# A change to a kernel

A Trainium2 kernel in raw Bass. Each change is traced through the code before it is run; then its result is given, and at the end why.

## The inputs

From the reference program:

~~~python
kernel_name = 'mk_flamingo_gated_d1_seqx_r8_191c3a'
~~~

The reference program's inputs, by name, type and shape:

~~~text
x: float32 [64, 128, 128]
ctx_1024: float32 [64, 77, 128]
g_xattn: float32 [1]
g_ffn: float32 [1]
L0_xattn_wq: float32 [128, 128]
L0_xattn_wk: float32 [128, 128]
L0_xattn_wv: float32 [128, 128]
L0_ffn_Wr: float32 [128, 8]
L0_ffn_br: float32 [8]
L0_ffn_W1: float32 [8, 128, 256]
L0_ffn_b1: float32 [8, 256]
L0_ffn_W2: float32 [8, 256, 128]
L0_ffn_b2: float32 [8, 128]
~~~

## The kernel

This version passes the check below. Parts that the changes do not touch are left out, as marked.

~~~python
from contextlib import ExitStack
import concourse.bass as bass
from concourse import mybir
ALU = mybir.AluOpType
ACT = mybir.ActivationFunctionType
AXIS_X = mybir.AxisListType.X
F32 = mybir.dt.float32
BF16 = mybir.dt.bfloat16
U32 = mybir.dt.uint32
EPS = 1e-5
HEAD_ROWS = 32
ATT_LAG = 2
EXPERT_LAG = 7
def upper(ap):
    return ap.bitcast(BF16).rearrange("p (n t) -> p n t", t=2)[:, :, 1]
def due(count):
    return not isinstance(count, int) or count > 0
def flamingo_kernel(nc, x, ctx_t, g_xattn, g_ffn, w_att_t, w_router, b_router, w1, b1, w2, b2, out):
    B, S, D = x.shape
    GROUPS, _, KEYS4 = ctx_t.shape
    NB = B // GROUPS
    KEYS = KEYS4 // NB
    KEYS_E = KEYS + KEYS % 2
    HEADS, DEPTH = 16, D // 16
    PER = 128 // HEAD_ROWS
    HG = HEADS // PER
    E = w_router.shape[1]
    HID = w1.shape[1] // E
    HC = HID // 128
    TOK = NB * S
    VW = 2 * DEPTH + 1
    SCALE = 1.0 / float(DEPTH) ** 0.5
    assert S == 128 and D == 128 and PER * HG == HEADS and E == 2 * NB
    SLOTS = B + EXPERT_LAG + 1
    BODY = 2 * NB
    FIRST = EXPERT_LAG + NB + 1
    LAST = B - NB
    assert (LAST - FIRST) % BODY == 0
    with ExitStack() as stack:
        def sb(name, shape, dt=F32):
            return stack.enter_context(nc.sbuf_tensor(name, shape, dt))
        def sem(name):
            return stack.enter_context(nc.semaphore(name))
# ... lines 44 to 64 left out
        expert_no = sb("expert_no", [128, NB, E])
        x_in = [sb(f"x_in{i}", [128, NB, D]) for i in range(2)]
        ctx_in = [sb(f"ctx_in{i}", [128, NB, KEYS]) for i in range(2)]
        mean_var = sb("mean_var", [128, 2, 2])
        var_eps = sb("var_eps", [128, 2])
        rstd = sb("rstd", [128, 2])
        shift = sb("shift", [128, 2])
        stats1 = sb("stats1", [128, 6])
        xn1 = sb("xn1", [128, D])
        xT1 = sb("xT1", [128, S])
        q_rows = [sb(f"q_rows{i}", [128, HEADS, HEAD_ROWS], BF16) for i in range(2)]
        k_rows = sb("k_rows", [KEYS_E, HEADS, HEAD_ROWS], BF16)
        v_cols = [sb(f"v_cols{i}", [KEYS, HEADS, VW], BF16) for i in range(4)]
        qT = [sb(f"qT{i}", [128, HG, S], BF16) for i in range(2)]
        qmT = sb("qmT", [128, HG, S], BF16)
        kT = [sb(f"kT{i}", [128, HG, PER, KEYS], BF16) for i in range(2)]
        neg_max = sb("neg_max", [128, HEADS])
        probs = [sb(f"probs{i}", [KEYS, PER * S]) for i in range(HG)]
        probs_lo = [sb(f"probs_lo{i}", [KEYS, PER * S], BF16) for i in range(HG)]
        o_sum = sb("o_sum", [128, HEADS, DEPTH])
        o_rden = sb("o_rden", [128, HEADS])
        o_norm = sb("o_norm", [128, HEADS, DEPTH])
        x1 = [sb(f"x1_{i}", [128, NB, D]) for i in range(2)]
        stats2 = sb("stats2", [128, 6])
        xn2 = sb("xn2", [128, D])
        xT2 = [sb(f"xT2_{i}", [128, TOK]) for i in range(2)]
        xT2_rest = [sb(f"xT2_rest{i}", [128, TOK]) for i in range(2)]
        xT2_mid = [sb(f"xT2_mid{i}", [128, TOK], BF16) for i in range(2)]
        xT2_lo = sb("xT2_lo", [128, TOK], BF16)
        logits0 = sb("logits0", [128, NB, E])
        logits = sb("logits", [128, NB, E])
        top8 = sb("top8", [128, NB, 8])
# ... lines 97 to 111 left out
        def bank(name):
            return stack.enter_context(nc.psum_tensor(name, [128, 512], F32))
# ... lines 114 to 116 left out
        y_bank = bank("y")
        o_bank = bank("o")
        bank_a = bank("bank_a")
        bank_b = bank("bank_b")
        W_LOADS = 6
        s_wa = sem("attention_weights_loaded")
# ... lines 123 to 129 left out
        s_zero = sem("k_rows_cleared")
        s_fill = sem("constants_made")
        s_wlo = sem("weights_lo_made")
        s_b2 = sem("b2_split_step")
        s_rstd = sem("rstd_made")
        s_place = sem("gates_placing_step")
        s_gates = sem("gates_made")
        s_mclr = sem("max_rows_cleared")
        s_xlo = sem("xT2_lo_made")
        s_wr = sem("wr_split_step")
        s_st1, s_mv1 = sem("stats1_made"), sem("mean_var1_made")
        s_ve, s_shift = sem("var_eps_made"), sem("shift_made")
        s_qlo, s_klo, s_vlo = sem("q_lo_made"), sem("k_lo_made"), sem("v_lo_made")
        s_kTd = sem("kT_made_by_dve")
        s_max = sem("max_made")
        s_mlo = sem("max_parts_made")
        s_plo = [sem(f"probs_lo_made{h}") for h in range(HG)]
        s_osum, s_orden, s_onorm, s_x1 = sem("o_sum_made"), sem("o_rden_made"), sem("o_norm_made"), sem("x1_made")
        s_st2, s_mv2 = sem("stats2_made"), sem("mean_var2_made")
        s_xrest = sem("xT2_rest_made")
        s_logit0 = sem("logits_summed")
        s_route = sem("routing_step")
        s_gate = sem("gate_step")
        s_acc = sem("expert_added")
        s_tanh = sem("tanh_made")
        s_xn1, s_xn2 = sem("xn1_made"), sem("xn2_made")
        s_xT1 = sem("xT1_made")
        s_qhi, s_khi, s_vhi = sem("q_hi_made"), sem("k_hi_made"), sem("v_hi_made")
        s_qT, s_qmT = sem("qT_made"), sem("qmT_made")
        s_kT = sem("kT_made")
        s_exp = sem("exp_made")
        s_relu = sem("hidden_made")
        s_xT2, s_xmid = sem("xT2_made"), sem("xT2_mid_made")
        s_gexp = sem("gap_exp_made")
        p_xT1, p_q, p_kv, p_qT, p_kT = (sem("pe_" + n) for n in ("xT1", "q", "kv", "qT", "kT"))
        p_max, p_qmT, p_st, p_pv = (sem("pe_" + n) for n in ("max_scores", "qmT", "scores", "values"))
        p_f1, p_f2 = sem("pe_hidden"), sem("pe_expert")
        p_xT2, p_rt = sem("pe_xT2"), sem("pe_router")
        KT_BY_ACT = 2
        ROUTE = 7
        router_out = slice(PER * KEYS, PER * KEYS + NB * 3 * E)
        FILLS_Q0, FILLS_KV, FILLS = 1, 7, 12
        def kt_view(rows):
            return bank_b[:].bitcast(BF16)[rows, 0:HG * 80].rearrange("p (h k) -> p h k", h=HG)[:, :, 0:KEYS]
        def slots(eng, slot):
            for s in range(FIRST):
                slot(s, s, 0)
            with eng.Fori(0, (LAST - FIRST) // BODY) as it:
                for n in range(FIRST, FIRST + BODY):
                    slot(it * BODY + n, n, it)
            for s in range(LAST, SLOTS):
                slot(s, s, 0)
        def active(s, lag):
            return not isinstance(s, int) or 0 <= s - lag < B
        def group_of(n, it, lag):
            return it * (BODY // NB) + (n - lag) // NB
        def group_at(s, n, it, lag):
            if (n - lag) % NB != 0 or not active(s, lag):
                return None
            return group_of(n, it, lag)
        block = stack.enter_context(nc.Block())
        @block.sync
        def _(sp):
            x_g = x.rearrange("(g i) s d -> g s i d", i=NB)
            out_g = out.rearrange("(g i) s d -> g s i d", i=NB)
            ctx_g = ctx_t.rearrange("g d (i k) -> g d i k", i=NB)
            def load(g, par):
                if due(NB * (g - 1)):
                    sp.wait_ge(s_x1, NB * (g - 1))
                sp.dma_start(x_in[par][:], x_g[g]).then_inc(s_x[par], 16)
                if due(NB * (g - 1)):
                    sp.wait_ge(p_kv, NB * (g - 1))
                sp.dma_start(ctx_in[par][:], ctx_g[g]).then_inc(s_ctx[par], 16)
            def store(g):
                sp.wait_ge(s_acc, E * (g + 1))
                sp.dma_start(out_g[g], result[:]).then_inc(s_out, 16)
            load(0, 0)
            sp.dma_start(w_att[:], w_att_t).then_inc(s_wa, 16)
            load(1, 1)
            sp.dma_start(w1_sb[:], w1).then_inc(s_w, 16)
            sp.dma_start(w2_sb[:], w2).then_inc(s_w, 16)
            load(2, 0)
            load(3, 1)
            store(0)
            with sp.Fori(4, GROUPS - 1, 2) as g0:
                load(g0, 0)
                store(g0 - 3)
                load(g0 + 1, 1)
                store(g0 - 2)
            for g in range(GROUPS - 3, GROUPS):
                store(g)
            sp.wait_ge(s_out, 16 * GROUPS)
        @block.tensor
        def _(pe):
            mm = nc.tensor.matmul
            def x1_transpose(b):
                if due(b - 1):
                    pe.wait_ge(s_qmT, b - 1)
                elif due(b):
                    pe.wait_ge(s_qT, b)
                pe.wait_ge(s_xn1, b + 1)
                nc.tensor.transpose(bank_a[:, 0:S], xn1[:], ident[:]).then_inc(p_xT1, 1)
            def project_q(b):
                pe.wait_ge(s_xT1, b + 1)
                mm(bank_a[:, 0:D], xT1[:], wq_sb, start=True, stop=True).then_inc(p_q, 1)
            def project_kv(b, n, it):
                pe.wait_ge(s_ctx[(n // NB) % 2], 16 * (it + n // BODY + 1))
                if due(b):
                    pe.wait_ge(s_kT, b)
                    pe.wait_ge(s_kTd, b)
                mm(bank_b[0:KEYS, 0:2 * D], ctx_in[(n // NB) % 2][:, n % NB, :], wkv_sb,
                   start=True, stop=True).then_inc(p_kv, 1)
            def transpose_q(b, n):
                pe.wait_ge(s_qlo, b + 1)
                if due(b - 1):
                    pe.wait_ge(s_mclr, b - 1)
                view = bank_a[:].bitcast(BF16)
                for h in range(HG):
                    last = nc.tensor.transpose(view[:, h * S:(h + 1) * S],
                                               q_rows[n % 2][:, h * PER:(h + 1) * PER, :], ident_b[:])
                last.then_inc(p_qT, 1)
            def x2_transpose(b, kv_done):
                pe.wait_ge(s_xn2, b + 1)
                if kv_done is not None:
                    pe.wait_ge(s_klo, kv_done)
                    pe.wait_ge(s_vlo, kv_done)
                elif due(b):
                    pe.wait_ge(s_xT2, b)
                    pe.wait_ge(s_kT, B)
                    pe.wait_ge(s_kTd, B)
                nc.tensor.transpose(bank_b[:, 0:S], xn2[:], ident[:]).then_inc(p_xT2, 1)
            def transpose_k(b):
                pe.wait_ge(s_klo, b + 1)
                pe.wait_ge(s_vlo, b + 1)
                if due(b - ATT_LAG):
                    pe.wait_ge(s_xT2, b - ATT_LAG)
                view = bank_b[:].bitcast(BF16)
                for h in range(HG):
                    last = nc.tensor.transpose(view[:, h * 80:h * 80 + KEYS_E],
                                               k_rows[:, h * PER:(h + 1) * PER, :],
                                               ident_b[0:KEYS_E, 0:KEYS_E])
                last.then_inc(p_kT, 1)
            def max_scores(b, n, h):
                pe.wait_ge(s_qT, b + 1)
                pe.wait_ge(s_kT, b + 1)
                pe.wait_ge(s_kTd, b + 1)
                if due(HG * b + h):
                    pe.wait_ge(s_max, HG * b + h)
                mm(max_bank[:, 0:PER * KEYS], qT[n % 2][:, h, :],
                   kT[n % 2][:, h, :, :], start=True, stop=True).then_inc(p_max, 1)
            def transpose_qm(b, n):
                pe.wait_ge(s_mlo, 2 * (b + 1))
                pe.wait_ge(s_qT, min(b + 2, B) if isinstance(b, int) else b + 2)
                view = bank_a[:].bitcast(BF16)
                for h in range(HG):
                    last = nc.tensor.transpose(view[:, h * S:(h + 1) * S],
                                               q_rows[n % 2][:, h * PER:(h + 1) * PER, :], ident_b[:])
                last.then_inc(p_qmT, 1)
            def scores(b, n, h):
                pe.wait_ge(s_qmT, b + 1)
                if due(HG * b + h):
                    pe.wait_ge(s_exp, HG * b + h)
                for j in range(PER):
                    last = mm(score_bank[0:KEYS, j * S:(j + 1) * S], kT[n % 2][:, h, j, :],
                              qmT[:, h, :], start=(j == 0), stop=True, skip_group_check=True)
                last.then_inc(p_st, 1)
            def values(b, n, h):
                if h == 0:
                    if due(b):
                        pe.wait_ge(s_osum, b)
                    if due(b):
                        pe.wait_ge(s_orden, b)
                pe.wait_ge(s_plo[h], b + 1)
                hi = upper(probs[h][:])
                for j in range(PER):
                    head = h * PER + j
                    o = o_bank[:, head * VW:(head + 1) * VW]
                    v = v_cols[n % 4][:, head, :]
                    mm(o, hi[:, j * S:(j + 1) * S], v, start=(head == 0), stop=False,
                       skip_group_check=True)
                    last = mm(o, probs_lo[h][:, j * S:(j + 1) * S], v, start=False, stop=True,
                              skip_group_check=True)
                last.then_inc(p_pv, 1)
            def route(g, s, par):
                pe.wait_ge(s_xlo, NB * (g + 1))
                pe.wait_ge(s_xmid, NB * (g + 1))
                pe.wait_ge(s_wr, 6)
                if active(s, 1):
                    pe.wait_ge(s_max, HG * (s - 1) + 1)
                else:
                    pe.wait_ge(s_max, HG * B)
                if due(g):
                    pe.wait_ge(s_logit0, g)
                pe.wait_ge(s_xT2, NB * (g + 1))
                hi = upper(xT2[par][:])
                for i in range(NB):
                    cut = slice(i * S, (i + 1) * S)
                    o = max_bank[:, router_out][:, i * 3 * E:(i + 1) * 3 * E]
                    mm(o, hi[:, cut], wr3[:], start=(i == 0), stop=False, skip_group_check=True)
                    mm(o, xT2_mid[par][:, cut], wr3[:], start=False, stop=False, skip_group_check=True)
                    last = mm(o, xT2_lo[:, cut], wr3[:], start=False, stop=True, skip_group_check=True)
                last.then_inc(p_rt, 1)
            def hidden_part(t, m, par, g):
                if m == 0:
# ... lines 334 to 339 left out
                o = hidden_bank[m % 2][:]
                w_hi = upper(w1_sb[:])
                mm(o, w_hi[:, cut], upper(xT2[par][:]), start=True, stop=False)
                mm(o, w1_lo[:, cut], upper(xT2[par][:]), start=False, stop=False)
                if m == 0:
                    pe.wait_ge(s_xmid, NB * (g + 1))
                mm(o, w_hi[:, cut], xT2_mid[par][:], start=False, stop=True).then_inc(p_f1, 1)
            def expert_out(e, m, tokens):
                if tokens[0] == 0:
# ... lines 349 to 351 left out
                    if isinstance(e, int) and e == 0:
                        pe.wait_ge(s_b2, 5)
                        pe.wait_ge(s_fill, FILLS)
                    bias = b2_split[:, None, m * D:(m + 1) * D].to_broadcast([96, NB, D])
                    mm(y_bank[:], ones_b[:], bias, start=True, stop=False, skip_group_check=True)
                for i in tokens:
                    cut = slice(i * S, (i + 1) * S)
                    for c in range(HC):
                        k = (HC * m + c) % 4
                        w = slice((HC * m + c) * D, (HC * m + c + 1) * D)
                        last = mm(y_bank[:, cut], hidden[k][:, cut], w2_sb[:, w], start=False,
                                  stop=(c == HC - 1), skip_group_check=True)
                if tokens[-1] == NB - 1:
                    last.then_inc(p_f2, 1)
            def slot(s, n, it):
                a, b, c = active(s, 0), active(s, 1), active(s, ATT_LAG)
# ... lines 368 to 374 left out
                def h_part(k):
                    if f:
                        hidden_part(4 * u + k, 2 * m0 + k, par, group_of(n, it, EXPERT_LAG))
                def y_part(which, tokens):
                    if (prev if which < 0 else f):
                        expert_out(2 * u + which, (m0 + which) % E, tokens)
# ... lines 381 to 431 left out
        def _(act):
            copy = nc.scalar.copy
            def exp_scores(b, n, h):
                act.wait_ge(p_st, HG * b + h + 1)
                if due(HG * (b - 1) + h + 1):
                    act.wait_ge(p_pv, HG * (b - 1) + h + 1)
                nc.scalar.activation(probs[h][:], score_bank[0:KEYS, 0:PER * S], ACT.Exp,
                                     scale=SCALE).then_inc(s_exp, 1)
            def norm(xn, x_rows, col, made, s):
                act.wait_ge(s_shift, s + 2)
                nc.scalar.activation(xn[:], x_rows, ACT.Identity, bias=shift[:, col:col + 1],
                                     scale=rstd[:, col:col + 1]).then_inc(made, 1)
            def norm1(s, n):
                if due(s + 1):
                    act.wait_ge(p_xT1, s + 1)
                norm(xn1, x_in[((n + 1) // NB) % 2][:, (n + 1) % NB, :], 0, s_xn1, s)
            def norm2(s, x_par, x_i):
                if due(s - 3):
                    act.wait_ge(p_xT2, s - 3)
                norm(xn2, x1[x_par][:, x_i, :], 1, s_xn2, s)
            def relu(u, m0, k):
                t, e, m = 4 * u + k, 2 * u + k // HC, m0 + k
                act.wait_ge(p_f1, t + 1)
                if due(e - 1):
                    act.wait_ge(p_f2, e - 1)
                nc.scalar.activation(hidden[m % 4][:], hidden_bank[m % 2][:], ACT.Relu,
                                     bias=b1_sb[:, m:m + 1]).then_inc(s_relu, 1)
            def slot(s, n, it):
# ... lines 460 to 466 left out
                if n == 4:
                    act.wait_ge(s_b2, 2)
                    act.wait_ge(s_fill, FILLS)
                    copy(b2_split[0:1, :], upper(b2_rows[0:1, :])).then_inc(s_b2, 1)
                    copy(b2_split[32:33, :], upper(b2_rest[32:33, :])).then_inc(s_b2, 1)
                    copy(b2_split[64:65, :], b2_rest2[64:65, :]).then_inc(s_b2, 1)
                if f:
                    relu(u, m0, 0)
                if a:
                    act.wait_ge(p_xT1, s + 1)
                    if due(s):
                        act.wait_ge(p_q, s)
                    copy(xT1[:], bank_a[:, 0:S]).then_inc(s_xT1, 1)
                if f:
                    relu(u, m0, 1)
                if c:
                    exp_scores(s - 2, n, 0)
                if a:
# ... lines 485 to 487 left out
                    if n == 0:
                        act.wait_ge(s_fill, FILLS_Q0)
                    if n == 1:
                        act.wait_ge(s_fill, FILLS)
                    q = bank_a[:, 0:D].rearrange("p (h d) -> p h d", h=HEADS)
                    copy(q_rows[n % 2][:, :, 0:2 * DEPTH].rearrange("p h (t d) -> p h t d", t=2),
                         q.unsqueeze(2).to_broadcast([128, HEADS, 2, DEPTH])).then_inc(s_qhi, 1)
                if c:
                    exp_scores(s - 2, n, 1)
                if a:
                    act.wait_ge(p_kv, s + 1)
                    if due(s):
                        act.wait_ge(p_kT, s)
                    if n == 0:
                        act.wait_ge(s_fill, FILLS_KV)
                    k = bank_b[0:KEYS, 0:D].rearrange("p (h d) -> p h d", h=HEADS)
                    k_out = k_rows[0:KEYS, :, 0:4 * DEPTH].rearrange("p h (t d) -> p h t d", t=4)
                    copy(k_out[:, :, 0:4:2, :][:, :, 0:2, :],
                         k.unsqueeze(2).to_broadcast([KEYS, HEADS, 2, DEPTH])).then_inc(s_khi, 1)
                    if due(HG * (s - 3)):
                        act.wait_ge(p_pv, HG * (s - 3))
                    v = bank_b[0:KEYS, D:2 * D].rearrange("p (h d) -> p h d", h=HEADS)
                    copy(v_cols[n % 4][:, :, 0:DEPTH], v).then_inc(s_vhi, 1)
                if c:
                    exp_scores(s - 2, n, 2)
                if f:
                    relu(u, m0, 2)
                if c:
                    exp_scores(s - 2, n, 3)
                if o:
                    norm2(s, x_par, x_i)
                if f:
                    relu(u, m0, 3)
                if gr is not None:
                    act.wait_ge(s_route, ROUTE * gr + 3)
                    nc.scalar.activation(gap_exp[:], top_gap[:], ACT.Exp).then_inc(s_gexp, 1)
                if a:
                    act.wait_ge(p_qT, s + 1)
                    if due(HG * (s - 1)):
                        act.wait_ge(p_max, HG * (s - 1))
                    copy(qT[n % 2][:].rearrange("p h s -> p (h s)"),
                         bank_a[:].bitcast(BF16)[:, 0:HG * S]).then_inc(s_qT, 1)
                if o:
                    act.wait_ge(p_xT2, s - 2)
                    copy(xT2[x_par][:, x_i * S:(x_i + 1) * S], bank_b[:, 0:S]).then_inc(s_xT2, 1)
                if active(s + 1, 0):
                    norm1(s, n)
                if active(s, 1):
                    act.wait_ge(p_qmT, s)
                    if due(HG * (s - 1)):
                        act.wait_ge(p_st, HG * (s - 1))
                    copy(qmT[:].rearrange("p h s -> p (h s)"),
                         bank_a[:].bitcast(BF16)[:, 0:HG * S]).then_inc(s_qmT, 1)
                if a:
# ... lines 542 to 544 left out
                    for j in range(KT_BY_ACT):
                        r = slice(HEAD_ROWS * j, HEAD_ROWS * (j + 1))
                        last = copy(kT[n % 2][r, :, j, :], kt_view(r))
                    last.then_inc(s_kT, 1)
                if o:
                    act.wait_ge(s_xrest, s - 2)
                    copy(xT2_mid[x_par][:, x_i * S:(x_i + 1) * S],
                         xT2_rest[x_par][:, x_i * S:(x_i + 1) * S]).then_inc(s_xmid, 1)
            act.dma_start(gates_in[:, 0:1], g_xattn.partition_broadcast(128)).then_inc(s_gin, 16)
# ... lines 554 to 563 left out
        def _(dve):
            V = nc.vector
            def norm1_stats(b, n, loads):
                dve.wait_ge(s_x[(n // NB) % 2], 16 * loads)
                if due(b):
                    dve.wait_ge(s_mv1, b)
                V.bn_stats(stats1[:], x_in[(n // NB) % 2][:, n % NB, :]).then_inc(s_st1, 1)
            def norm_columns(s):
                return slice(0 if active(s + 1, 0) else 1, 2 if active(s, ATT_LAG + 1) else 1)
            def norm_var(s):
                if active(s + 1, 0):
                    dve.wait_ge(s_mv1, s + 2)
                if active(s, ATT_LAG + 1):
                    dve.wait_ge(s_mv2, s - ATT_LAG)
                if due(s + 1):
                    dve.wait_ge(s_rstd, s + 1)
                cols = norm_columns(s)
                V.tensor_scalar_add(var_eps[:, cols], mean_var[:, cols, 1], EPS).then_inc(s_ve, 1)
            def norm_shift(s):
                dve.wait_ge(s_rstd, s + 2)
                cols = norm_columns(s)
                V.scalar_tensor_tensor(out=shift[:, cols], in0=mean_var[:, cols, 0], scalar=-1.0,
                                       in1=rstd[:, cols], op0=ALU.mult, op1=ALU.mult).then_inc(s_shift, 1)
            def head_max(b, h):
                dve.wait_ge(p_max, HG * b + h + 1)
                if h == 0:
                    if due(b):
                        dve.wait_ge(s_mlo, 2 * b)
                V.tensor_reduce(neg_max[:, h * PER:(h + 1) * PER],
                                max_bank[:, 0:PER * KEYS].rearrange("p (j k) -> p j k", j=PER),
                                AXIS_X, ALU.max, negate=True).then_inc(s_max, 1)
            def add_expert(e, m, par, g):
                dve.wait_ge(p_f2, e + 1)
# ... lines 597 to 604 left out
                for i in range(NB):
                    last = V.scalar_tensor_tensor(
                        out=dst[:, i, :], in0=y_bank[:, i * D:(i + 1) * D], scalar=gates[par][:, i, m:m + 1],
                        in1=src[:, i, :], op0=ALU.mult, op1=ALU.add)
                last.then_inc(s_acc, 1)
            def logits_sum(g, s):
                r0 = ROUTE * g
                dve.wait_ge(p_rt, g + 1)
                if active(s, 1):
                    dve.wait_ge(p_max, HG * (s - 1) + 2)
                if due(r0):
                    dve.wait_ge(s_route, r0)
                V.tensor_reduce(logits0[:], max_bank[:, router_out].rearrange(
                    "p (i t e) -> p i e t", i=NB, t=3), AXIS_X, ALU.add).then_inc(s_logit0, 1)
            def logits_bias(g):
                dve.wait_ge(s_logit0, g + 1)
                if due(g):
                    dve.wait_ge(s_gates, g)
                V.tensor_tensor(logits[:], logits0[:], br_sb[:, None, :].to_broadcast([128, NB, E]),
                                ALU.add).then_inc(s_route, 1)
            def route_max(g):
                for i in range(NB):
                    last = V.max(top8[:, i, :], logits[:, i, :])
                last.then_inc(s_route, 1)
            def route_gap(g):
                dve.wait_ge(s_route, ROUTE * g + 2)
                if due(g):
                    dve.wait_ge(s_gexp, g)
                V.tensor_tensor(top_gap[:], top8[:, :, 1], top8[:, :, 0],
                                ALU.subtract).then_inc(s_route, 1)
            def route_index(g):
                for i in range(NB):
                    last = V.max_index(top8_at[:, i, :], top8[:, i, :], logits[:, i, :])
                last.then_inc(s_route, 1)
            def route_masks(g):
                dve.wait_ge(s_route, ROUTE * g + 5)
                V.tensor_tensor(first[:], expert_no[:], top8_at[:, :, 0:1].to_broadcast([128, NB, E]),
                                ALU.is_equal)
                V.tensor_tensor(second[:], expert_no[:], top8_at[:, :, 1:2].to_broadcast([128, NB, E]),
                                ALU.is_equal).then_inc(s_route, 1)
            def gate_sum(g):
                dve.wait_ge(s_gexp, g + 1)
                V.tensor_scalar_add(gap_one[:], gap_exp[:], 1.0).then_inc(s_route, 1)
            def gate_inverse(g):
                dve.wait_ge(s_route, ROUTE * g + 4)
                V.reciprocal(gap_inv[:], gap_one[:]).then_inc(s_route, 1)
            def gate_first(g):
                dve.wait_ge(s_route, ROUTE * g + 6)
                dve.wait_ge(s_tanh, 1)
                V.tensor_scalar(gate1[:], gap_inv[:], tanh_g[:, 1:2], None, ALU.mult).then_inc(s_gate, 1)
            def gate_second(g):
                dve.wait_ge(s_gate, 2 * g + 1)
                V.tensor_tensor(gate2[:], gate1[:], gap_exp[:], ALU.mult).then_inc(s_gate, 1)
            def split_experts(part):
                half = slice(part * (E * HID // 2), (part + 1) * (E * HID // 2))
                if part == 0:
                    dve.wait_ge(s_w, 16 * W_LOADS)
                V.tensor_tensor(w1_lo[:, half], w1_sb[:, half], upper(w1_sb[:])[:, half], ALU.subtract).then_inc(s_wlo, 1)
            def split_router():
                dve.wait_ge(s_w, 16 * W_LOADS)
                V.tensor_tensor(wr_rest[:], wr_sb[:], upper(wr_sb[:]), ALU.subtract).then_inc(s_wr, 1)
                V.tensor_copy(wr3[:, 0, :], upper(wr_sb[:])).then_inc(s_wr, 1)
                dve.wait_ge(s_wr, 2)
                V.tensor_tensor(wr_rest2[:], wr_rest[:], upper(wr_rest[:]), ALU.subtract).then_inc(s_wr, 1)
                V.tensor_copy(wr3[:, 1, :], upper(wr_rest[:])).then_inc(s_wr, 1)
                dve.wait_ge(s_wr, 4)
                V.tensor_copy(wr3[:, 2, :], wr_rest2[:]).then_inc(s_wr, 2)
            def slot(s, n, it):
# ... lines 673 to 679 left out
                o = active(s, ATT_LAG + 1)
                ob, on = s - ATT_LAG - 1, n - ATT_LAG - 1
                o_par = (on // NB) % 2
                if 3 <= n < 5:
                    split_experts(n - 3)
                if n == 4:
                    split_router()
                if n == 0:
                    dve.wait_ge(s_fill, FILLS)
                if loop or 1 <= u <= B:
                    add_expert(2 * u - 2, (m0 - 2) % E, ((n - 1 - EXPERT_LAG) // NB) % 2,
                               group_of(n, it, EXPERT_LAG + 1))
                if o:
                    dve.wait_ge(p_pv, HG * (ob + 1))
                    if due(ob):
                        dve.wait_ge(s_onorm, ob)
                    heads = o_bank[:, 0:HEADS * VW].rearrange("p (h v) -> p h v", h=HEADS)
                    V.tensor_reduce(o_sum[:], heads[:, :, 0:2 * DEPTH].rearrange("p h (t d) -> p h d t", t=2),
                                    AXIS_X, ALU.add).then_inc(s_osum, 1)
                    V.reciprocal(o_rden[:], heads[:, :, 2 * DEPTH]).then_inc(s_orden, 1)
                ahead = loop or s + 1 < B
                if ahead:
                    norm1_stats(s + 1, n + 1, it + (n + 1) // BODY + 1)
                if o:
                    dve.wait_ge(s_osum, ob + 1)
                    dve.wait_ge(s_orden, ob + 1)
                    if due(ob):
                        dve.wait_ge(s_x1, ob)
                    V.tensor_tensor(o_norm[:], o_sum[:], o_rden[:].unsqueeze(2).to_broadcast(
                        [128, HEADS, DEPTH]), ALU.mult).then_inc(s_onorm, 1)
                if b:
                    head_max(s - 1, 0)
                if o:
                    dve.wait_ge(s_onorm, ob + 1)
                    dve.wait_ge(s_tanh, 1)
                    if on % NB == 0:
                        if due(E * group_of(n, it, ATT_LAG + 1) - 2 * E + 1):
                            dve.wait_ge(s_acc, E * group_of(n, it, ATT_LAG + 1) - 2 * E + 1)
                    V.scalar_tensor_tensor(out=x1[o_par][:, on % NB, :],
                                           in0=o_norm[:].rearrange("p h d -> p (h d)"),
                                           scalar=tanh_g[:, 0:1], in1=x_in[o_par][:, on % NB, :],
                                           op0=ALU.mult, op1=ALU.add).then_inc(s_x1, 1)
                if o:
                    dve.wait_ge(s_x1, ob + 1)
                    if due(ob):
                        dve.wait_ge(s_mv2, ob)
                    V.bn_stats(stats2[:], x1[o_par][:, on % NB, :]).then_inc(s_st2, 1)
                if gr is not None:
# ... lines 728 to 735 left out
                if o:
                    dve.wait_ge(s_st2, ob + 1)
                if (ahead or o) and due(s + 1):
                    dve.wait_ge(s_shift, s + 1)
                if a:
                    dve.wait_ge(s_qhi, s + 1)
                    V.tensor_tensor(q_rows[n % 2][:, :, 2 * DEPTH:3 * DEPTH],
                                    bank_a[:, 0:D].rearrange("p (h d) -> p h d", h=HEADS),
                                    q_rows[n % 2][:, :, 0:DEPTH], ALU.subtract).then_inc(s_qlo, 1)
                if ahead:
                    V.bn_aggr(mean_var[:, 0, :], stats1[:]).then_inc(s_mv1, 1)
# ... lines 747 to 753 left out
                    route_max(gr)
                if (ahead or o) and gr is not None:
                    norm_shift(s)
                if loop or 1 <= u <= B:
                    add_expert(2 * u - 1, (m0 - 1) % E, ((n - 1 - EXPERT_LAG) // NB) % 2,
                               group_of(n, it, EXPERT_LAG + 1))
                if gr is not None:
                    route_gap(gr)
                if (ahead or o) and gr is None:
                    norm_shift(s)
                if a:
                    dve.wait_ge(s_khi, s + 1)
                    dve.wait_ge(s_vhi, s + 1)
                    V.tensor_tensor(k_rows[0:KEYS, :, DEPTH:2 * DEPTH],
                                    bank_b[0:KEYS, 0:D].rearrange("p (h d) -> p h d", h=HEADS),
                                    k_rows[0:KEYS, :, 0:DEPTH], ALU.subtract).then_inc(s_klo, 1)
                if a:
                    V.tensor_tensor(v_cols[n % 4][:, :, DEPTH:2 * DEPTH],
                                    bank_b[0:KEYS, D:2 * D].rearrange("p (h d) -> p h d", h=HEADS),
                                    v_cols[n % 4][:, :, 0:DEPTH], ALU.subtract).then_inc(s_vlo, 1)
                bb, q = s - 1, q_rows[(n - 1) % 2]
                if b:
                    head_max(s - 1, 3)
                if b:
                    dve.wait_ge(s_max, HG * (bb + 1))
                    V.tensor_copy(q[:, :, 3 * DEPTH], upper(neg_max[:])).then_inc(s_mlo, 1)
                    V.tensor_tensor(q[:, :, 3 * DEPTH + 1], neg_max[:], upper(neg_max[:]),
                                    ALU.subtract).then_inc(s_mlo, 1)
                if gr is not None:
                    gate_sum(gr)
                    route_index(gr)
                    gate_inverse(gr)
# ... lines 786 to 788 left out
                if o:
                    cols = slice((on % NB) * S, (on % NB + 1) * S)
                    dve.wait_ge(s_xT2, ob + 1)
                    V.tensor_tensor(xT2_rest[o_par][:, cols], xT2[o_par][:, cols],
                                    upper(xT2[o_par][:])[:, cols], ALU.subtract).then_inc(s_xrest, 1)
                if a:
                    dve.wait_ge(p_kT, s + 1)
                    if due(HG * (s - 1)):
                        dve.wait_ge(p_st, HG * (s - 1))
                    for j in range(KT_BY_ACT, PER):
                        r = slice(HEAD_ROWS * j, HEAD_ROWS * (j + 1))
                        last = V.tensor_copy(kT[n % 2][r, :, j, :], kt_view(r))
                    last.then_inc(s_kTd, 1)
            norm1_stats(0, 0, 1)
            dve.wait_ge(s_st1, 1)
            V.bn_aggr(mean_var[:, 0, :], stats1[:]).then_inc(s_mv1, 1)
            norm_var(-1)
            norm_shift(-1)
            slots(dve, slot)
        @block.gpsimd
        def _(pool):
            G = nc.gpsimd
            def probs_low(b, h):
                pool.wait_ge(s_exp, HG * b + h + 1)
                if due(HG * (b - 1) + h + 1):
                    pool.wait_ge(p_pv, HG * (b - 1) + h + 1)
                G.tensor_tensor(probs_lo[h][:], probs[h][:], upper(probs[h][:]),
                                ALU.subtract).then_inc(s_plo[h], 1)
            def slot(s, n, it):
                c, f = active(s, ATT_LAG), active(s, EXPERT_LAG)
                u = s - EXPERT_LAG
                m0 = 2 * ((n - EXPERT_LAG) % NB)
                x_par, x_i = ((n - 4) // NB) % 2, (n - 4) % NB
                gr = group_at(s, n, it, EXPERT_LAG)
                if n == 2:
                    split_b2()
                if n == 3:
                    split_b2_again()
                if c and due(s - 1):
                    pool.wait_ge(p_qmT, s - 1)
                if active(s, ATT_LAG + 2):
                    pool.wait_ge(s_xmid, s - 3)
                    if x_i == 0:
                        if due(group_of(n, it, ATT_LAG + 2)):
                            pool.wait_ge(p_rt, group_of(n, it, ATT_LAG + 2))
                    cut = slice(x_i * S, (x_i + 1) * S)
                    G.tensor_tensor(xT2_lo[:, cut], xT2_rest[x_par][:, cut], xT2_mid[x_par][:, cut],
                                    ALU.subtract).then_inc(s_xlo, 1)
                if c:
                    G.memset(q_rows[n % 2][:, :, 3 * DEPTH:3 * DEPTH + 2], 0.0).then_inc(s_mclr, 1)
                    probs_low(s - 2, 0)
                norm_rstd(s)
                if c:
                    probs_low(s - 2, 1)
                    probs_low(s - 2, 2)
                    probs_low(s - 2, 3)
                if gr is not None:
                    place_gates(gr, (n - EXPERT_LAG) // NB % 2)
            def place_gates(g, par):
                pool.wait_ge(s_route, ROUTE * g + 7)
                pool.wait_ge(s_gate, 2 * g + 2)
                G.tensor_tensor(first_g[:], first[:], gate1[:].unsqueeze(2).to_broadcast([128, NB, E]),
                                ALU.mult).then_inc(s_place, 1)
                G.tensor_tensor(second_g[:], second[:], gate2[:].unsqueeze(2).to_broadcast([128, NB, E]),
                                ALU.mult).then_inc(s_place, 1)
                pool.wait_ge(s_place, 2 * (g + 1))
                if due(g - 1):
                    pool.wait_ge(s_acc, E * (g - 1))
                G.tensor_tensor(gates[par][:], first_g[:], second_g[:], ALU.add).then_inc(s_gates, 1)
            def split_b2():
                pool.wait_ge(s_w, 16 * W_LOADS)
                G.tensor_tensor(b2_rest[:], b2_rows[:], upper(b2_rows[:]), ALU.subtract).then_inc(s_b2, 1)
            def split_b2_again():
                pool.wait_ge(s_b2, 1)
                G.tensor_tensor(b2_rest2[:], b2_rest[:], upper(b2_rest[:]), ALU.subtract).then_inc(s_b2, 1)
            def norm_rstd(s):
                if active(s + 1, 0) or active(s, ATT_LAG + 1):
                    pool.wait_ge(s_ve, s + 2)
                    if due(s + 1):
                        pool.wait_ge(s_shift, s + 1)
                        pool.wait_ge(s_xn1, min(s + 1, B) if isinstance(s, int) else s + 1)
                    if due(s - ATT_LAG - 1):
                        pool.wait_ge(s_xn2, s - ATT_LAG - 1)
                    cols = slice(0 if active(s + 1, 0) else 1, 2 if active(s, ATT_LAG + 1) else 1)
                    G.tensor_tensor(rstd[:, cols], var_eps[:, cols], power[:, cols], ALU.pow).then_inc(s_rstd, 1)
            G.memset(power[:], -0.5).then_inc(s_power, 1)
            G.memset(ident[:], 0.0).then_inc(s_ident0, 1)
            G.memset(ident_b[:], 0.0).then_inc(s_ident0, 1)
            pool.wait_ge(s_ident0, 2)
            for t in (ident, ident_b):
                G.affine_select(out=t[:], in_=t[:], compare_op=ALU.not_equal, fill=1.0, base=0,
                                pattern=[[-1, 128]], channel_multiplier=1).then_inc(s_ident, 1)
            pool.wait_ge(s_power, 1)
            norm_rstd(-1)
            G.memset(q_rows[0][:], 0.0).then_inc(s_fill, 1)
            G.memset(k_rows[:], 0.0).then_inc(s_zero, 1)
            pool.wait_ge(s_zero, 1)
            G.memset(k_rows[:, :, 3 * DEPTH:3 * DEPTH + 2], 1.0).then_inc(s_fill, 1)
            for t in v_cols:
                G.memset(t[:, :, 2 * DEPTH:VW], 1.0).then_inc(s_fill, 1)
            for t in (kT[0], q_rows[1], kT[1]):
                G.memset(t[:], 0.0).then_inc(s_fill, 1)
            G.memset(ones_b[:], 1.0).then_inc(s_fill, 1)
            G.iota(expert_no[:], pattern=[[0, NB], [1, E]], base=0, channel_multiplier=0,
                   allow_small_or_imprecise_dtypes=True).then_inc(s_fill, 1)
            G.memset(b2_split[:], 0.0).then_inc(s_fill, 1)
            slots(pool, slot)
def kernel(x, ctx_1024, g_xattn, g_ffn, L0_xattn_wq, L0_xattn_wk, L0_xattn_wv, L0_ffn_Wr, L0_ffn_br,
           L0_ffn_W1, L0_ffn_b1, L0_ffn_W2, L0_ffn_b2):
    import numpy as np
    import concourse.bacc as bacc
    from concourse.bass_utils import run_bass_kernel_spmd
    x = np.asarray(x)
    ctx = np.asarray(ctx_1024)
    B, K, D = ctx.shape
    E, _, H = np.asarray(L0_ffn_W1).shape
# ... lines 905 to 916 left out
    arrays = {k: np.ascontiguousarray(v) for k, v in arrays.items()}
    nc = bacc.Bacc("TRN2", target_bir_lowering=False, num_devices=1)
    aps = [nc.dram_tensor(k, v.shape, mybir.dt.from_np(v.dtype), kind="ExternalInput").ap()
           for k, v in arrays.items()]
    out = nc.dram_tensor("out", x.shape, F32, kind="ExternalOutput").ap()
# ... lines 922 to 925 left out
~~~

## The check

Each version is built for the chip and then run in the instruction-level simulator with its race detector on. The run must end, and the outputs must be finite and agree with the reference within bounds. A version can fail by a data race, a semaphore race, a deadlock, NaN or inf, wrong values, a read of memory that it has not written, or a refusal by the build. The simulator fills memory that was never written with NaN and refuses most reads of bytes that still belong to an earlier tile. The race detector takes semaphore waits and drains, with what follows from them, as order. Queue order serves between TensorE's matmuls and transposes, except in the row-tile case below; on another engine it does not order a compute instruction's write after an earlier compute instruction's read, whatever the distance. It also counts as data races, when nothing orders them, two engines on one PSUM bank and 32-partition quadrant, reads included; two matmuls from different row tiles of one tiling mode into one bank and quadrant; and two Pool instructions in which different Q7 cores both read or both write the same 16 partitions, the cores being counted from each operand's start partition. A wait on an engine's compute instruction covers its earlier compute instructions. Most reads of SBUF or PSUM bytes last written under another tensor's name are refused, padding included.

## Change 1, to the kernel above

~~~diff
--- before.py
+++ after.py
@@ -28,7 +28,7 @@
     HID = w1.shape[1] // E
     HC = HID // 128
     TOK = NB * S
-    VW = 2 * DEPTH + 1
+    VW = DEPTH + 1
     SCALE = 1.0 / float(DEPTH) ** 0.5
     assert S == 128 and D == 128 and PER * HG == HEADS and E == 2 * NB
     SLOTS = B + EXPERT_LAG + 1
@@ -74,14 +74,12 @@
         xT1 = sb("xT1", [128, S])
         q_rows = [sb(f"q_rows{i}", [128, HEADS, HEAD_ROWS], BF16) for i in range(2)]
         k_rows = sb("k_rows", [KEYS_E, HEADS, HEAD_ROWS], BF16)
-        v_cols = [sb(f"v_cols{i}", [KEYS, HEADS, VW], BF16) for i in range(4)]
+        v_cols = [sb(f"v_cols{i}", [KEYS, HEADS, VW]) for i in range(4)]
         qT = [sb(f"qT{i}", [128, HG, S], BF16) for i in range(2)]
         qmT = sb("qmT", [128, HG, S], BF16)
         kT = [sb(f"kT{i}", [128, HG, PER, KEYS], BF16) for i in range(2)]
         neg_max = sb("neg_max", [128, HEADS])
         probs = [sb(f"probs{i}", [KEYS, PER * S]) for i in range(HG)]
-        probs_lo = [sb(f"probs_lo{i}", [KEYS, PER * S], BF16) for i in range(HG)]
-        o_sum = sb("o_sum", [128, HEADS, DEPTH])
         o_rden = sb("o_rden", [128, HEADS])
         o_norm = sb("o_norm", [128, HEADS, DEPTH])
         x1 = [sb(f"x1_{i}", [128, NB, D]) for i in range(2)]
@@ -139,12 +137,11 @@
         s_wr = sem("wr_split_step")
         s_st1, s_mv1 = sem("stats1_made"), sem("mean_var1_made")
         s_ve, s_shift = sem("var_eps_made"), sem("shift_made")
-        s_qlo, s_klo, s_vlo = sem("q_lo_made"), sem("k_lo_made"), sem("v_lo_made")
+        s_qlo, s_klo = sem("q_lo_made"), sem("k_lo_made")
         s_kTd = sem("kT_made_by_dve")
         s_max = sem("max_made")
         s_mlo = sem("max_parts_made")
-        s_plo = [sem(f"probs_lo_made{h}") for h in range(HG)]
-        s_osum, s_orden, s_onorm, s_x1 = sem("o_sum_made"), sem("o_rden_made"), sem("o_norm_made"), sem("x1_made")
+        s_orden, s_onorm, s_x1 = sem("o_rden_made"), sem("o_norm_made"), sem("x1_made")
         s_st2, s_mv2 = sem("stats2_made"), sem("mean_var2_made")
         s_xrest = sem("xT2_rest_made")
         s_logit0 = sem("logits_summed")
@@ -154,7 +151,7 @@
         s_tanh = sem("tanh_made")
         s_xn1, s_xn2 = sem("xn1_made"), sem("xn2_made")
         s_xT1 = sem("xT1_made")
-        s_qhi, s_khi, s_vhi = sem("q_hi_made"), sem("k_hi_made"), sem("v_hi_made")
+        s_qhi, s_khi, s_v = sem("q_hi_made"), sem("k_hi_made"), sem("v_made")
         s_qT, s_qmT = sem("qT_made"), sem("qmT_made")
         s_kT = sem("kT_made")
         s_exp = sem("exp_made")
@@ -252,7 +249,7 @@
                 pe.wait_ge(s_xn2, b + 1)
                 if kv_done is not None:
                     pe.wait_ge(s_klo, kv_done)
-                    pe.wait_ge(s_vlo, kv_done)
+                    pe.wait_ge(s_v, kv_done)
                 elif due(b):
                     pe.wait_ge(s_xT2, b)
                     pe.wait_ge(s_kT, B)
@@ -260,7 +257,7 @@
                 nc.tensor.transpose(bank_b[:, 0:S], xn2[:], ident[:]).then_inc(p_xT2, 1)
             def transpose_k(b):
                 pe.wait_ge(s_klo, b + 1)
-                pe.wait_ge(s_vlo, b + 1)
+                pe.wait_ge(s_v, b + 1)
                 if due(b - ATT_LAG):
                     pe.wait_ge(s_xT2, b - ATT_LAG)
                 view = bank_b[:].bitcast(BF16)
@@ -296,19 +293,12 @@
             def values(b, n, h):
                 if h == 0:
                     if due(b):
-                        pe.wait_ge(s_osum, b)
-                    if due(b):
-                        pe.wait_ge(s_orden, b)
-                pe.wait_ge(s_plo[h], b + 1)
-                hi = upper(probs[h][:])
+                        pe.wait_ge(s_onorm, b)
+                pe.wait_ge(s_exp, HG * b + h + 1)
                 for j in range(PER):
                     head = h * PER + j
-                    o = o_bank[:, head * VW:(head + 1) * VW]
-                    v = v_cols[n % 4][:, head, :]
-                    mm(o, hi[:, j * S:(j + 1) * S], v, start=(head == 0), stop=False,
-                       skip_group_check=True)
-                    last = mm(o, probs_lo[h][:, j * S:(j + 1) * S], v, start=False, stop=True,
-                              skip_group_check=True)
+                    last = mm(o_bank[:, head * VW:(head + 1) * VW], probs[h][:, j * S:(j + 1) * S],
+                              v_cols[n % 4][:, head, :], start=(head == 0), stop=True, skip_group_check=True)
                 last.then_inc(p_pv, 1)
             def route(g, s, par):
                 pe.wait_ge(s_xlo, NB * (g + 1))
@@ -507,7 +497,7 @@
                     if due(HG * (s - 3)):
                         act.wait_ge(p_pv, HG * (s - 3))
                     v = bank_b[0:KEYS, D:2 * D].rearrange("p (h d) -> p h d", h=HEADS)
-                    copy(v_cols[n % 4][:, :, 0:DEPTH], v).then_inc(s_vhi, 1)
+                    copy(v_cols[n % 4][:, :, 0:DEPTH], v).then_inc(s_v, 1)
                 if c:
                     exp_scores(s - 2, n, 2)
                 if f:
@@ -694,18 +684,15 @@
                     if due(ob):
                         dve.wait_ge(s_onorm, ob)
                     heads = o_bank[:, 0:HEADS * VW].rearrange("p (h v) -> p h v", h=HEADS)
-                    V.tensor_reduce(o_sum[:], heads[:, :, 0:2 * DEPTH].rearrange("p h (t d) -> p h d t", t=2),
-                                    AXIS_X, ALU.add).then_inc(s_osum, 1)
-                    V.reciprocal(o_rden[:], heads[:, :, 2 * DEPTH]).then_inc(s_orden, 1)
+                    V.reciprocal(o_rden[:], heads[:, :, DEPTH]).then_inc(s_orden, 1)
                 ahead = loop or s + 1 < B
                 if ahead:
                     norm1_stats(s + 1, n + 1, it + (n + 1) // BODY + 1)
                 if o:
-                    dve.wait_ge(s_osum, ob + 1)
                     dve.wait_ge(s_orden, ob + 1)
                     if due(ob):
                         dve.wait_ge(s_x1, ob)
-                    V.tensor_tensor(o_norm[:], o_sum[:], o_rden[:].unsqueeze(2).to_broadcast(
+                    V.tensor_tensor(o_norm[:], heads[:, :, 0:DEPTH], o_rden[:].unsqueeze(2).to_broadcast(
                         [128, HEADS, DEPTH]), ALU.mult).then_inc(s_onorm, 1)
                 if b:
                     head_max(s - 1, 0)
@@ -763,14 +750,9 @@
                     norm_shift(s)
                 if a:
                     dve.wait_ge(s_khi, s + 1)
-                    dve.wait_ge(s_vhi, s + 1)
                     V.tensor_tensor(k_rows[0:KEYS, :, DEPTH:2 * DEPTH],
                                     bank_b[0:KEYS, 0:D].rearrange("p (h d) -> p h d", h=HEADS),
                                     k_rows[0:KEYS, :, 0:DEPTH], ALU.subtract).then_inc(s_klo, 1)
-                if a:
-                    V.tensor_tensor(v_cols[n % 4][:, :, DEPTH:2 * DEPTH],
-                                    bank_b[0:KEYS, D:2 * D].rearrange("p (h d) -> p h d", h=HEADS),
-                                    v_cols[n % 4][:, :, 0:DEPTH], ALU.subtract).then_inc(s_vlo, 1)
                 bb, q = s - 1, q_rows[(n - 1) % 2]
                 if b:
                     head_max(s - 1, 3)
@@ -808,12 +790,6 @@
         @block.gpsimd
         def _(pool):
             G = nc.gpsimd
-            def probs_low(b, h):
-                pool.wait_ge(s_exp, HG * b + h + 1)
-                if due(HG * (b - 1) + h + 1):
-                    pool.wait_ge(p_pv, HG * (b - 1) + h + 1)
-                G.tensor_tensor(probs_lo[h][:], probs[h][:], upper(probs[h][:]),
-                                ALU.subtract).then_inc(s_plo[h], 1)
             def slot(s, n, it):
                 c, f = active(s, ATT_LAG), active(s, EXPERT_LAG)
                 u = s - EXPERT_LAG
@@ -836,12 +812,7 @@
                                     ALU.subtract).then_inc(s_xlo, 1)
                 if c:
                     G.memset(q_rows[n % 2][:, :, 3 * DEPTH:3 * DEPTH + 2], 0.0).then_inc(s_mclr, 1)
-                    probs_low(s - 2, 0)
                 norm_rstd(s)
-                if c:
-                    probs_low(s - 2, 1)
-                    probs_low(s - 2, 2)
-                    probs_low(s - 2, 3)
                 if gr is not None:
                     place_gates(gr, (n - EXPERT_LAG) // NB % 2)
             def place_gates(g, par):
@@ -885,7 +856,7 @@
             pool.wait_ge(s_zero, 1)
             G.memset(k_rows[:, :, 3 * DEPTH:3 * DEPTH + 2], 1.0).then_inc(s_fill, 1)
             for t in v_cols:
-                G.memset(t[:, :, 2 * DEPTH:VW], 1.0).then_inc(s_fill, 1)
+                G.memset(t[:, :, DEPTH:VW], 1.0).then_inc(s_fill, 1)
             for t in (kT[0], q_rows[1], kT[1]):
                 G.memset(t[:], 0.0).then_inc(s_fill, 1)
             G.memset(ones_b[:], 1.0).then_inc(s_fill, 1)
~~~

### Trace

1. The diff, hunk by hunk.
- `VW` goes from 17 to 9 (DEPTH = 128 // 16 = 8).
- `v_cols` becomes fp32 `[KEYS, 16, 9]`; `probs_lo` and `o_sum` are removed.
- Semaphores `s_vlo`, `s_plo`, `s_osum` are removed; `s_vhi` is renamed `s_v`.
- `x2_transpose` and `transpose_k` wait on `s_v` in place of `s_vlo` (bank_b).
- `values`: waits on `s_onorm` and `s_exp`; one fp32 matmul per head into o_bank.
- The ScalarE copy of v from bank_b increments `s_v`.
- VectorE: the `o_sum` reduce goes; the reciprocal reads `heads[:, :, DEPTH]`.
- `o_norm` reads `heads[:, :, 0:DEPTH]` from o_bank; the `s_osum` wait goes.
- VectorE: `dve.wait_ge(s_vhi, s + 1)` and the v_lo subtract go.
- Pool: `probs_low` and its four calls go; the ones column is at `DEPTH:VW`.

2. o_bank shapes and operands. Head 0 writes columns 0:9, head 7 writes 63:72, head 15 writes 135:144, inside the 512-column bank. The stationary operand is fp32 `probs[h]`, [KEYS, 128] per j; the moving operand is fp32 `v_cols`, [KEYS, 9]. Both are in SBUF and of one dtype. The output starts at byte 36·head, a multiple of 4. Whether an fp32 matmul with an odd free size of 9 is accepted, the Trainium skill does not say. `start=(head == 0)` clears the bits of the whole bank, and heads 1 to 15 write disjoint columns with clear bits, so each overwrites.

3. Who writes `v_cols` before the first read? Columns 0:8 come from the ScalarE copy, column 8 from the Pool memset. The memsets are still four, so the `s_fill` counts 1, 1, 4, 3, 1, 1, 1 total 12 = FILLS, and the v memsets are increments 3 to 6, below `FILLS_KV` = 7. ScalarE waits `act.wait_ge(s_fill, FILLS_KV)` at n = 0. `values(b)` waits on `s_exp`, raised by an exp in slot b + 2, which covers ScalarE's v copy of slot b. The index `n % 4` passed to `values` comes from the tensor `slot`, which is left out and unchanged.

4. Reuse of o_bank and probs. Readers of o_bank for item ob are the reciprocal and now the `o_norm` multiply, both behind `dve.wait_ge(p_pv, HG * (ob + 1))`. `values(b, h=0)` waits `s_onorm >= b`: b = 1 needs 1, raised by `o_norm` of item 0, the last o_bank read; b = B − 1 needs B − 1. The multiply has one PSUM input and one SBUF input, which is legal. `heads` is set under the first `if o:` of the same slot. `o_rden` keeps `s_onorm` for its overwrite and `s_orden` for its read. For `probs[h]`, item 0, h = 3 waits `s_exp >= 4`, and item 5, h = 0 waits 21. The overwrite in `exp_scores` waits `p_pv >= HG * (b - 1) + h + 1`, and the PE is now the only reader. These close.

5. Deadlock? `o_norm` for ob runs in VectorE slot ob + 3, early, after `norm1_stats`. Between the old `s_orden` point and the new `s_onorm` point lie only the waits on `s_x` and `s_mv1`, and `s_x1 >= ob`. `s_mv1` and `s_x1` are VectorE's own earlier increments. `load(g)` waits `s_x1 >= NB * (g - 1)`, made in slot NB·(g − 1) + 2, before the need in slot NB·g − 1 when NB ≥ 4 (y_bank's 512 columns with NB·D give NB = 4: slot 4g − 2 against 4g − 1). No cycle forms.

6. TensorE writes into bank_b. `transpose_k(b)` waits `s_klo >= b + 1` and `s_v >= b + 1`: VectorE's k read and ScalarE's k and v reads are complete. `x2_transpose` waits the same pair at `kv_done`. `s_v` rises once per active slot, as `s_vlo` did. The PE side is ordered.

7. ScalarE against VectorE on bank_b. In slot s ScalarE runs two copies in a row: `bank_b[0:KEYS, 0:D]` into `k_rows` with `then_inc(s_khi, 1)`, then `bank_b[0:KEYS, D:2 * D]` into `v_cols` with `then_inc(s_v, 1)`. VectorE's k_lo subtract reads `bank_b[0:KEYS, 0:D]`. Before the change it waited `s_khi` and `s_vhi`, so both ScalarE reads were over. After the change only `dve.wait_ge(s_khi, s + 1)` stands in front of it. That covers the k copy and earlier ScalarE work, not the v copy issued after it. Both instructions read bank_b, partitions 0 to KEYS − 1, quadrant 0 at least. The Trainium skill, page "PSUM — Partial Sum Buffer", states that two engines on one bank and quadrant collide, read against read included and at disjoint columns too. The check counts this as a data race.

8. Does another wait order the subtract after the v copy? Slot 0: o is false, b is false, gr is None, no expert is due. VectorE's waits before the subtract are `s_fill >= 12`, `s_x`, `s_qhi >= 1`, `s_rstd >= 2` in `norm_shift(0)`, and `s_khi >= 1`. `s_qhi` comes from a ScalarE copy ahead of the k copy. `s_rstd >= 2` comes from `norm_rstd(0)` on Pool, which waits `s_ve >= 2`, `s_shift >= 1` and `s_xn1 >= 1`. `s_xn1 = 1` precedes the x transpose of item 0, so it precedes ScalarE's slot 0 copies. None follows the v copy. Lines 728 to 735 and 747 to 753 of the vector `slot` are left out; they carry no wait on `s_vhi`, since the name is removed and the diff does not touch them.

9. The other direction: is the v copy ordered after the subtract? Its only own wait is `p_pv >= HG * (s - 3)`, not due for s ≤ 3. For s = 5 it is `p_pv >= 8`, the values of item 1, which wait `s_onorm >= 1` from slot 3. Nothing on ScalarE waits on `s_klo`. At s = 0 the earlier waits `p_kv >= 1` and `s_fill >= 7` know nothing of VectorE's subtract. The pair is unordered in slot 0. In a middle slot and in slot B − 1, `head_max(s - 1, ·)` waits on `p_max`, whose `s_qT`, `s_kT` inputs stem from ScalarE's slot s − 1; whether the PE order adds more there lies in the unseen tensor `slot`. Slot 0 decides without it.

10. Waits lost with `probs_low`: Pool's `s_exp` and `p_pv` waits. Pool's remaining writes keep their own guards: the `q_rows` memset has `p_qmT >= s - 1`, `xT2_lo` has `s_xmid` and `p_rt`, `rstd` has `s_shift`, `s_xn1`, `s_xn2`, and `place_gates` has `s_route`, `s_gate`, `s_acc`. The memset and the `rstd` power, now neighbours, touch different tensors, both from partition 0, so the cores match.

11. Weighing. The values are right in form: fp32 probabilities times fp32 v with a ones column. A refusal of the fp32 matmul with nine columns is possible but not shown by any rule. The unordered ScalarE and VectorE reads of bank_b follow from the printed lines and arise in slot 0, on every schedule, since no semaphore chain links them. The forecast is a data race on bank_b between the v copy and the k_lo subtract.

Verdict before the run: it fails with a data race (chance of passing: 7 in 100).

### Result

The version failed with a data race.

~~~text
PsumBankConflict: PSUM bank conflict (core 0): DVE READ(bank_b) and the earlier Activation READ(bank_b) both use PSUM bank 7, partitions 0-31, and nothing orders them: the earlier instruction is Activation instruction #12 and engine DVE is only synchronized with Activation instructions through #11.
Prior Instruction I-3799 : ACT TensorCopy out=[dt.float32@v_cols0_set:[[144, 77], [9, 16], [1, 8]]] in=[dt.float32@bank_b_set+128:[[512, 77], [1, 128]]]  update:S[v_made]++1
Current Instruction I-5352 : DVE TensorTensor wait:S[k_hi_made]>=1 out=[dt.bfloat16@k_rows_set+8:[[512, 77], [32, 16], [1, 8]]] in=[dt.float32@bank_b_set:[[512, 77], [1, 128]], dt.bfloat16@k_rows_set:[[512, 77], [32, 16], [1, 8]]] op=AluOpType.subtract  update:S[k_lo_made]++1
~~~

## Trying a fix

Steps 7 to 9 found this fault: I-5352, the k_lo subtract waiting only `k_hi_made` >= 1, reads bank_b beside I-3799, the v copy, Activation #12, while DVE knows Activation only through #11. The repair must make the subtract wait for `s_v`.

~~~diff
--- before.py
+++ after.py
@@ -751,4 +751,5 @@
                 if a:
                     dve.wait_ge(s_khi, s + 1)
+                    dve.wait_ge(s_v, s + 1)
                     V.tensor_tensor(k_rows[0:KEYS, :, DEPTH:2 * DEPTH],
                                     bank_b[0:KEYS, 0:D].rearrange("p (h d) -> p h d", h=HEADS),
~~~

`s_v` reaches s + 1 when the v copy of slot s completes, so both ScalarE reads of bank_b precede the subtract in every slot. It has the place and count of the removed `s_vhi` wait, and the copy needs only values of item s − 4, whose `s_onorm` count comes from an earlier VectorE slot, so no cycle is expected. The remaining risk is the unproven fp32 matmul with nine columns, or an order that `probs_low` supplied to left-out lines. Chance of passing: 88 in 100.

The patched version passed the check.

The run confirms that the added wait closes the reported conflict; the patched version was not run on a chip. It cures the fault: the overlap of the v copy with the k_lo subtract, which it rules out, is the collision itself. The "must" before the patch is too strict, since the rule asks only that the two reads be ordered, in either direction. The forecast's "needs only values of item s − 4" is too narrow: the copy also follows `act.wait_ge(p_kv, s + 1)`. That no cycle forms rested also on the left-out tensor `slot`; the passing run settles it for this check. Putting `s_v` in place of `s_khi` would likewise do, since the v copy follows the k copy on ScalarE.

## Why change 1 failed

The deciding rule comes from the Trainium skill, page "PSUM — Partial Sum Buffer": two engines must not access one bank and quadrant at once, read against read included. Before the change `dve.wait_ge(s_vhi, s + 1)` kept the k_lo subtract behind the v copy as well. By that page a chip would be harmed whenever the two reads overlap, with error 1004 and mostly wrong data for the readers (not run on a chip).

The trace in hindsight. The forecast of a data race was right. Step 8's list of VectorE's waits is incomplete: in slot 0 the printed lines also wait `s_mv1 >= 1` in `norm1_stats(1)` and `s_shift >= 1`. Both are VectorE's own increments, so its conclusion stands. The doubt in steps 2 and 11 over the fp32 matmul with nine columns is settled for this check: the patched version keeps that matmul, builds and passes. Step 3 rested on the unseen tensor `slot`. Step 5 inferred NB = 4, and its "only" passes over `dve.wait_ge(s_orden, ob + 1)`, which waits for VectorE's own reciprocal, so its conclusion stands. Step 9's "Nothing on ScalarE waits on `s_klo`" could not be read from the printed lines alone, since parts of the ScalarE block are left out; the message, in which the v copy is the earlier instruction and nothing orders the pair, bears it out for slot 0. Step 8 ruled out only a wait on `s_vhi` in the left-out lines; the message shows that no other wait there ordered the pair.

To carry over. When an instruction is removed together with the wait in front of it, check each neighbouring instruction on that engine that stood behind the same wait. Look in particular for accesses, reads included, to a PSUM bank and quadrant that another engine also reads or writes, at disjoint columns too.
